# A change to a kernel

A Trainium2 kernel in raw Bass. Each change is traced through the code before it is run; then its result is given, and at the end why.

## The inputs

From the reference program:

~~~python
kernel_name = 'mk_flamingo_gated_d2_seqx_r8_8b44d5'
~~~

The reference program's inputs, by name, type and shape:

~~~text
x: float32 [8, 128, 256]
ctx_2048: float32 [8, 128, 256]
g_xattn: float32 [2]
g_ffn: float32 [2]
L0_xattn_ssm_kernel: float32 [16, 256]
L0_xattn_D: float32 [16]
L0_ffn_gate_w: float32 [32, 256]
L0_ffn_w_gate_up: float32 [32, 256, 352]
L0_ffn_w_down: float32 [32, 176, 256]
L0_ffn_ws_gate_up: float32 [256, 704]
L0_ffn_ws_down: float32 [352, 256]
L1_xattn_encoding: float32 [2, 1, 1, 256, 8]
L1_xattn_Wq: float32 [128, 128]
L1_xattn_bq: float32 [128]
L1_xattn_Wk: float32 [128, 128]
L1_xattn_bk: float32 [128]
L1_xattn_Wv: float32 [128, 128]
L1_xattn_bv: float32 [128]
L1_xattn_Wm: float32 [128, 128]
L1_xattn_bm: float32 [128]
L1_ffn_router_w: float32 [256, 8]
L1_ffn_Wa: float32 [8, 256, 128]
L1_ffn_Wb: float32 [8, 128, 256]
~~~

## The kernel

This version passes the check below. Parts that the changes do not touch are left out, as marked.

~~~python
from contextlib import ExitStack
import concourse.bass as bass
from concourse import mybir
F32 = mybir.dt.float32
BF16 = mybir.dt.bfloat16
I32 = mybir.dt.int32
ALU = mybir.AluOpType
ACT = mybir.ActivationFunctionType
AX = mybir.AxisListType.X
B, S, L = 8, 128, 256
P = 128
LB = L // P
T = B * S
NH, HD = 16, 8
# ... lines 15 to 19 left out
SLOTC = 64
KT0 = E0 * SLOTC // P
SH = 2 * INTER
SHF = [(0, 128), (128, 128), (256, 96)]
# ... lines 24 to 32 stand in the diff
    with es:
        def sb(name, shape, dt=F32):
            return es.enter_context(nc.sbuf_tensor(name, shape, dt))
        def sem(name):
            return es.enter_context(nc.semaphore(name))
# ... lines 38 to 44 stand in the diff
        XNT = CTX[:, :, :].rearrange("p b l -> p (b l)").rearrange("p (k t) -> p k t", k=LB)
        R1 = sb("R1", [P, 8192])
        R2 = sb("R2", [P, 16384])
        V9 = sb("V9", [P, LB, B, NH, HD + 1])
# ... lines 49 to 52 left out
        WG = sb("WG", [P, NRING, LB, 2 * INTER])
        WD = sb("WD", [HI, NRING, 2, L])
        IDF = sb("IDF", [P, P])
# ... lines 56 to 58 left out
        WST = R1[:, 0:512].rearrange("p (w n) -> p w n", w=4)
        WT = sb("WT", [P, 4, P])
        PWT = sb("PWT", [P, 2, P])
        BST = R1[0:6, 512:640]
        BT = sb("BT", [P, 6])
        BVB = sb("BVB", [P, P])
        GW = sb("GW", [E0, L])
        GT = sb("GT", [P, LB, E0])
        RW = sb("RW", [P, LB, E1])
        GR = sb("GR", [P, 4])
        TGT = sb("TGT", [P, 4])
        STT = sb("STT", [P, B, 6])
        MV = sb("MV", [P, B, 2])
        RS = sb("RS", [P, B])
# ... lines 73 to 78 stand in the diff
        ENC = sb("ENC", [P, LB, 2, HD])
        IOT = sb("IOT", [P, CAP], F32)
        RM = sb("RM", [P, B, E0])
        LTG = sb("LTG", [P, NG, NG])
        PS = es.enter_context(nc.psum_tensor("PS", [P, 8, 512], F32))
        def r2(a, n, pat=None, **kw):
            v = R2[:, a:a + n]
            return v.rearrange(pat, **kw) if pat else v
# ... lines 87 to 93 left out
        def rope_views(base):
            return dict(a=base[:, 0:512], b=base[:, 512:1024],
                        parts=base[:, 1024:1792].bitcast(BF16).rearrange("p (s n) -> p s n", s=3))
        KR = rope_views(SA[:, :, :].rearrange("p s n -> p (s n)")[:, 0:1024 + 768])
        EB = SA[:, 2, 0:512].rearrange("p (k f c) -> p k f c", k=LB, f=2)
# ... lines 99 to 114 left out
        SC = small(256).rearrange("p (b e) -> p b e", b=B)
# ... lines 116 to 129 left out
        WS = sb("WS", [P, KT0])
        TH = sb("TH", [P, 2, 256])
        A1 = sb("A1", [P, 512])
        AT = sb("AT", [HI, 2, 2, 2, SLOTC])
# ... lines 134 to 162 stand in the diff
        EQ4 = small4(64).rearrange("p (b e) -> p b e", b=B)
        PF4 = small4(64).rearrange("p (b e) -> p b e", b=B)
        EX4 = small4(64).rearrange("p (b e) -> p b e", b=B)
        C4 = small4(8)
# ... lines 167 to 171 left out
        ld_ctx, ld_x, ld_ssm, ld_w, ld_enc, ld_g, ld_sh = (sem(n) for n in (
            "ld_ctx", "ld_x", "ld_ssm", "ld_w", "ld_enc", "ld_g", "ld_sh"))
        ld_exp = [sem(f"ld_exp{i}") for i in range(NRING)]
        kpad_out, ld_tt, const_ok, kpad_ok = (sem(n) for n in ("kpad_out", "ld_tt", "const_ok", "kpad_ok"))
# ... lines 176 to 179 left out
        kp_pe, kp_free, kp_parts, kp_out = sem("kp_pe"), sem("kp_free"), sem("kp_parts"), sem("kp_out")
        cast_in, cast_out = sem("cast_in"), sem("cast_out")
        enc_ok, f_ok = sem("enc_ok"), sem("f_ok")
        ln_var, ln_pow, ln_ok = sem("ln_var"), sem("ln_pow"), sem("ln_ok")
        ot_pe, ot_x = sem("ot_pe"), sem("ot_x")
        rows_out, zrow_out = sem("rows_out"), sem("zrow_out")
        xt_pe, xt_act = sem("xt_pe"), sem("xt_act")
        lg_pe, ss_ok, ex_ok, selb_ok, pos_pe = (sem(n) for n in ("lg_pe", "ss_ok", "ex_ok", "selb_ok", "pos_pe"))
        sh_pe, sh_th, sh_act = sem("sh_pe"), sem("sh_th"), sem("sh_act")
        oh_ok, oht_pe, oht_ok, ix_pe, ix_ok = (sem(n) for n in ("oh_ok", "oht_pe", "oht_ok", "ix_pe", "ix_ok"))
        xg_in = [sem(f"xg_in{i}") for i in range(4)]
        xb_pe, xb_act, gu_pe, th_ok, at_ok, y_pe, y_ok = (sem(n) for n in (
            "xb_pe", "xb_act", "gu_pe", "th_ok", "at_ok", "y_pe", "y_ok"))
# ... lines 193 to 208 stand in the diff
        def _(sp):
            sp.dma_start(CTX[:, :, :], ctx_in.rearrange("b s l -> s b l")).then_inc(ld_ctx, 16)
            sp.dma_start(KPAD[:, P:P + L], ssm).then_inc(ld_ssm, 16)
            sp.dma_start(DSK[:, :], dskip.rearrange("(h a) -> h a", a=1)).then_inc(ld_ssm, 16)
            sp.dma_start(X[:, :, :], x.rearrange("b s l -> s b l")).then_inc(ld_x, 16)
            sp.wait_ge(kpad_ok, 1)
            sp.dma_start(kpad_d.ap(), KPAD).then_inc(kpad_out, 16)
            sp.wait_ge(kpad_out, 16)
            tap = bass.AP(tensor=kpad_d, offset=1, ap=[[1, P], [P + L, NH], [1, L]])
            sp.dma_start(TT, tap).then_inc(ld_tt, 16)
# ... lines 219 to 221 left out
            for c in range(QC):
                sp.wait_ge(kp_parts, c + 1)
                sp.dma_start(kparts_d.ap().rearrange("s p n -> p s n")[:, :, c * 512:c * 512 + 512],
                             KR["parts"]).then_inc(kp_out, 16)
            sp.wait_ge(ln_ok, 2)
            sp.dma_start(rows_d.ap()[1:T + 1, :].rearrange("(b s) l -> s b l", b=B), XN[:, :, :])\
              .then_inc(rows_out, 16)
            for e in range(NRING, E0):
                sp.wait_ge(y_pe, (e - NRING) // 2 + 1)
                sp.dma_start(WG[:, e % NRING, :, :], wgu[e].rearrange("(k p) f -> p k f", p=P))\
# ... lines 232 to 271 stand in the diff
                  .then_inc(out_dma, 16)
            sp.wait_ge(out_dma, 32)
            sp.wait_ge(zrow_out, 16)
        @block.gpsimd
        def _(pool):
            n = [0]
            def done(ins):
                n[0] += 1
                ins.then_inc(pool_step, 1)
                pool.wait_ge(pool_step, n[0])
            done(pool.memset(IDF[:, :], 0.0))
# ... lines 283 to 317 stand in the diff
                    pool.wait_ge(conv_done, h - 3)
                head = KT[:, :, h * HD:h * HD + HD]
                pool.tensor_tensor(KV[:, h % 4, :].rearrange("p (k j i) -> p k j i", j=HD, i=HD),
                                   head.unsqueeze(3).to_broadcast([P, LB * B, HD, HD]),
# ... lines 322 to 339 left out
                if h == 7:
                    pool.iota(RH[:, :, :, 0], [[P, B], [0, KT0]], base=0, channel_multiplier=0,
                              allow_small_or_imprecise_dtypes=True).then_inc(const_ok, 1)
                    pool.iota(RH[:, :, :, 1], [[0, B], [0, KT0]], base=1, channel_multiplier=1,
                              allow_small_or_imprecise_dtypes=True).then_inc(const_ok, 1)
                    done(pool.memset(SELE[:, :, :], 0.0))
                    for s in range(3):
                        done(pool.affine_select(out=SELE[:, :, :], in_=SELE[:, :, :], compare_op=ALU.not_equal,
                                                fill=1.0, base=-s * E1, pattern=[[-1, E1], [0, P]],
                                                channel_multiplier=1))
                    pool.memset(V9[:, :, :, :, HD:HD + 1], 1.0).then_inc(const_ok, 1)
                if h == 9:
# ... lines 352 to 358 stand in the diff
            for k in range(KT0):
                if k >= 4:
                    pool.wait_ge(xb_pe, k - 3)
# ... lines 362 to 375 stand in the diff
            def job(dst, src):
                act.wait_ge(job_pe, jn[0] + 1)
                act.activation(dst, src, ACT.Copy).then_inc(job_act, 1)
# ... lines 379 to 381 left out
            def casts(parts, a, k, sem_in):
                for s in range(2):
                    act.wait_ge(cast_in, 2 * k + s + 1)
                    act.activation(parts[:, s, :], a, ACT.Copy).then_inc(cast_out, 1)
# ... lines 386 to 402 left out
            def turn_in(base):
                for g in range(4):
                    act.wait_ge(xt_pe, base + g + 1)
                    act.activation(XNT[:, g // 2, (g % 2) * 512:(g % 2) * 512 + 512], bank(6 + g % 2), ACT.Copy)\
                        .then_inc(xt_act, 1)
# ... lines 408 to 419 left out
            for k in range(KT0):
# ... lines 421 to 423 left out
                act.activation(XB[:, k % 2, :, :], PS[:, 1, 0:256], ACT.Copy).then_inc(xb_act, 1)
                act.wait_ge(oht_pe, k + 1)
                act.activation(OHT[:, k, :], PS[:, 6 + k % 2, :].bitcast(BF16), ACT.Copy).then_inc(oht_ok, 1)
# ... lines 427 to 429 left out
                act.activation(TH[0:HI, k % 2, :], PS[0:HI, 2 + k % 2, 0:256], ACT.Tanh, scale=0.5)\
                    .then_inc(th_ok, 1)
# ... lines 432 to 447 stand in the diff
            act.activation(CPT[:, :], PS[0:24, 3, :].bitcast(BF16), ACT.Copy).then_inc(ct_ok, 1)
            for u in range(2 * E1):
                act.wait_ge(cb_pe, u + 1)
                if u >= 2:
                    act.wait_ge(ae_ok, u - 1)
# ... lines 453 to 460 stand in the diff
                if jn[0] >= 2:
# ... lines 462 to 471 left out
            for g in range(4):
                lb, b0 = divmod(4 * g, B)
                job([turn(CR[:, b0 + i, lb, :], i * P) for i in range(4)])
            pe.wait_ge(ln_ok, 1)
            for g in range(4):
                lb, b0 = divmod(4 * g, B)
# ... lines 478 to 484 left out
            def conv(h):
# ... lines 486 to 490 left out
                b0 = 2 + 2 * (h % 2)
                pe.matmul(PS[:, b0, :], TT[:, h, 0:P], KV[:, h % 4, 0:512], start=True, stop=True)
# ... lines 493 to 505 stand in the diff
                for i in range(4):
                    fs.append(lambda bk_, i=i: pe.matmul(PS[:, bk_, i * P:i * P + P],
                                                         CTX[:, b0 + i, lb * P:lb * P + P], WT[:, 1, :],
                                                         start=True, stop=True))
                job(fs)
            for h in range(NH):
                conv(h)
# ... lines 513 to 519 stand in the diff
            for g in range(4):
# ... lines 521 to 525 left out
            def turn_in(base, wait_free):
                for g in range(4):
                    if g >= 2:
                        pe.wait_ge(xt_act, base + g - 1)
                    for i in range(4):
                        t = (g % 2) * 4 + i
                        last = pe.transpose(PS[:, 6 + g % 2, i * P:i * P + P],
                                            XN[:, t, (g // 2) * P:(g // 2) * P + P], IDF[:, :])
                    last.then_inc(xt_pe, 1)
# ... lines 535 to 630 left out
            for b in range(B):
# ... lines 632 to 634 left out
                for k in range(KT0):
                    if b == 0:
                        pe.wait_ge(y_ok, k + 1)
                    for s in range(3):
                        last = pe.matmul(o, OHT[:, k, b * P:b * P + P], Y[:, k, s, :], start=False,
# ... lines 640 to 665 stand in the diff
                    pe.wait_ge(p_ok, G - 1)
# ... lines 667 to 728 stand in the diff
                                     start=(k == 0), stop=(k == 1))
# ... lines 730 to 767 left out
        def _(dve):
            n = [0]
            def done(ins):
                n[0] += 1
                ins.then_inc(dve_step, 1)
# ... lines 773 to 803 stand in the diff
            for k in range(LB):
                ins = dve.tensor_copy(EB[:, k].rearrange("p f (d h) -> p f d h", h=NH),
                                      bc(ENC[:, k], [P, 2, HD, NH], 3))
            ins.then_inc(enc_ok, 1)
            def two(v):
                return v.rearrange("p (b n) -> p b n", b=2)
            def rope(c, R, bias, sem_pe, sem_free, sem_parts, out_wait, cast0, b0):
                dve.wait_ge(sem_pe, c + 1)
                if out_wait:
                    out_wait()
                dve.scalar_tensor_tensor(out=two(R["a"]), in0=two(PS[:, b0, :]), scalar=BT[:, bias:bias + 1],
                                         in1=bc(FQ[:, 0, :], [P, 2, L], 1), op0=ALU.add, op1=ALU.mult)
                dve.scalar_tensor_tensor(out=two(R["b"]), in0=two(PS[:, b0 + 1, :]), scalar=BT[:, bias + 1:bias + 2],
                                         in1=bc(FQ[:, 1, :], [P, 2, L], 1), op0=ALU.add, op1=ALU.mult)\
                    .then_inc(sem_free, 1)
                dve.wait_ge(sem_free, c + 1)
                dve.tensor_tensor(R["a"], R["a"], R["b"], ALU.add).then_inc(cast_in, 1)
                dve.wait_ge(cast_out, 2 * cast0 + 1)
                dve.tensor_tensor(R["a"], R["a"], R["parts"][:, 0, :], ALU.subtract).then_inc(cast_in, 1)
                dve.wait_ge(cast_out, 2 * cast0 + 2)
                dve.tensor_tensor(R["parts"][:, 2, :], R["a"], R["parts"][:, 1, :], ALU.subtract)\
                    .then_inc(sem_parts, 1)
# ... lines 826 to 828 left out
                def w():
                    if c >= 1:
                        dve.wait_ge(kp_out, 16 * c)
# ... lines 832 to 841 left out
            def zmul(h):
                dve.wait_ge(conv_done, h + 1)
                b0 = 2 + 2 * (h % 2)
# ... lines 845 to 858 left out
            for g in range(4):
                dve.wait_ge(ot_pe, g + 1)
                v = X[:, 2 * g:2 * g + 2, :].rearrange("p b l -> p (b l)")
                ins = dve.scalar_tensor_tensor(out=v, in0=PS[:, 2 + g, :], scalar=TGT[:, 0:1], in1=v,
# ... lines 863 to 869 stand in the diff
            done(dve.tensor_reduce(GS, LG.rearrange("p b (g k) -> p b g k", g=NG), AX, ALU.max))
            sh4 = [P, B, NG, NG]
            dve.tensor_tensor(C1, bc(GS, sh4, 2), bc(GS, sh4, 3), ALU.is_gt)
# ... lines 873 to 880 left out
            for b in range(B):
                ins = dve.max(M8[:, b, :], SC[:, b, :])
# ... lines 883 to 965 left out
            for k in range(KT0):
                silu(k)
# ... lines 968 to 986 stand in the diff
                                  AX, ALU.max).then_inc(s_max, 1)
            def maxparts(b):
                dve.wait_ge(s_max, NH * (b + 1))
                if b >= 1:
                    dve.wait_ge(ms_ok, b)
                if b >= 1:
                    dve.wait_ge(mt_pe, b)
                m = MX.rearrange("p h m -> p (h m)")
                done(dve.tensor_scalar(MS[:, 0, :], m, -1.0, None, ALU.mult))
                done(dve.scalar_tensor_tensor(out=MXR, in0=m, scalar=-1.0, in1=MS[:, 0, :], op0=ALU.mult,
# ... lines 997 to 1060 stand in the diff
                                   bc(RS[:, :], s8, 2), ALU.mult))
            for b in range(B):
                ins = dve.max(M84[:, b, :], LG4[:, b, :])
# ... lines 1064 to 1066 left out
            dve.tensor_tensor(LG4, LG4, bc(M84[:, :, 0], s8, 2), ALU.subtract).then_inc(ss4_ok, 1)
# ... lines 1068 to 1119 left out
~~~

## The check

Each version is built for the chip and then run in the instruction-level simulator with its race detector on. The run must end, and the outputs must be finite and agree with the reference within bounds. A version can fail by a data race, a semaphore race, a deadlock, NaN or inf, wrong values, a read of memory that it has not written, or a refusal by the build. The simulator fills memory that was never written with NaN and refuses most reads of bytes that still belong to an earlier tile.

## Change 1, to the kernel above

~~~diff
--- before.py
+++ after.py
@@ -24,9 +24,10 @@
 NRING = 6
 E1, RANK, TOPK1 = 8, 128, 2
 EPS = 1e-5
-TERMS = [(0, 0), (0, 1), (1, 0), (0, 2), (2, 0), (1, 1)]
-NT = len(TERMS) * HD
+NT = 9 * HD
 SROWS = NT + 3
+UN = NH // 2
+LEAD = 11
 def build(nc, x, ctx_in, g_xattn, g_ffn, ssm, dskip, gate_w, wgu, wdn, wsgu, wsdn, enc,
           wq, bq, wk, bk, wv, bv, wm, bm, rw, wa, wb, out):
     es = ExitStack()
@@ -38,7 +39,7 @@
         kpad_d = nc.dram_tensor("kpad_d", [NH, P + L], F32, kind="Internal")
         rows_d = nc.dram_tensor("rows_d", [T + 1, L], F32, kind="Internal")
         kparts_d = nc.dram_tensor("kparts_d", [3, P, T * 2], BF16, kind="Internal")
-        qparts_d = nc.dram_tensor("qparts_d", [3, P, T * 2], BF16, kind="Internal")
+        qparts_d = nc.dram_tensor("qparts_d", [5, P, T * 2], BF16, kind="Internal")
         X = sb("X", [P, B, L])
         XN = sb("XN", [P, B, L])
         CTX = sb("CTX", [P, B, L])
@@ -73,6 +74,8 @@
         RSA = sb("RSA", [P, B])
         RSB = sb("RSB", [P, B])
         MH = sb("MH", [P, B])
+        NQ = sb("NQ", [P, B])
+        BMG = sb("BMG", [P, 1])
         KPAD = R1[0:NH, 640:640 + P + L]
         DSK = sb("DSK", [NH, 1])
         ZROW = sb("ZROW", [1, L])
@@ -134,29 +137,34 @@
         YR = sb("YR", [P, L])
         THS = R2[:, 8192:8192 + 1024].rearrange("p (s n) -> p s n", s=2)
         A1S = R2[:, 9216:9216 + 512]
-        KST = R1[:, 0:4096].bitcast(BF16).rearrange("p (s h n) -> p s h n", s=2, h=NH)
-        QST = R1[:, 4096:8192].bitcast(BF16).rearrange("p (s h n) -> p s h n", s=2, h=NH)
+        def stacks(r1, r2_):
+            return [r1.bitcast(BF16)[:, i * 4096:i * 4096 + 4096].rearrange("p (h n) -> p h n", h=NH)
+                    for i in range(2)] + [r2_.bitcast(BF16).rearrange("p (h n) -> p h n", h=NH)]
+        KST = stacks(R1[:, 0:4096], r2(8192, 2048))
+        QST = stacks(R1[:, 4096:8192], r2(10240, 2048))
         QR = rope_views(R2[:, 0:1792])
-        PE_ = r2(2048, 2048, "p (s h m n) -> p s h m n", s=2, h=2, m=LB)
-        MX = r2(4096, 32, "p (h m) -> p h m", h=NH)
-        MXR = r2(4128, 32)
-        MS = r2(4160, 48).bitcast(BF16).rearrange("p (s n) -> p s n", s=3)
-        MR = r2(4224, 64).bitcast(BF16)
-        RO = r2(4288, 32, "p (m h) -> p m h", m=LB)
-        ON = r2(4352, 256, "p (m d h) -> p m d h", m=LB, d=HD)
-        OT = r2(4608, 256)
-        TMP = r2(4864, 256)
-        WA = r2(8192, 2048, "p (e k r) -> p e k r", e=E1, k=LB)
-        WB = r2(10240, 2048, "p (e n) -> p e n", e=E1)
+        PX = r2(2048, 4096, "p (s h m n) -> p s h m n", s=4, h=2, m=LB)
+        MX = r2(6144, 32, "p (h m) -> p h m", h=NH)
+        MXR = r2(6176, 32)
+        MS = r2(6208, 48).bitcast(BF16).rearrange("p (s n) -> p s n", s=3)
+        MR = r2(6272, 64).bitcast(BF16)
+        RO = r2(6336, 32, "p (m h) -> p m h", m=LB)
+        ON = r2(6400, 256, "p (m d h) -> p m d h", m=LB, d=HD)
+        OT = r2(6656, 256)
+        TMP = r2(6912, 256)
+        SQ = r2(7168, 256)
+        OTS = r2(12288, 2048, "p (s q n) -> p s q n", s=2, q=NH // 4)
+        V32 = r2(14336, 2048, "p (s m h c) -> p s m h c", s=2, m=LB, h=NH)
+        WGF = WG[:, :, :, :].rearrange("p s k f -> p (s k f)")
+        WA = WGF[:, 0:2048].rearrange("p (e k r) -> p e k r", e=E1, k=LB)
+        WB = WGF[:, 2048:4096].rearrange("p (e n) -> p e n", e=E1)
         CB = r2(12288, 1024, "p (s n) -> p s n", s=2)
         AE = r2(13312, 1024, "p (s n) -> p s n", s=2)
-        SQ = r2(14336, 256)
         b4 = [14592]
         def small4(n):
             a = b4[0]
             b4[0] += n
             return r2(a, n)
-        NQ = small4(8)
         LG4 = small4(64).rearrange("p (b e) -> p b e", b=B)
         M84 = small4(64).rearrange("p (b e) -> p b e", b=B)
         GT4 = small4(64).rearrange("p (b e) -> p b e", b=B)
@@ -193,16 +201,19 @@
         mo_pe, mo_x = sem("mo_pe"), sem("mo_x")
         qp_pe, qp_free, qp_parts = sem("qp_pe"), sem("qp_free"), sem("qp_parts")
         qp_out = [sem(f"qp_out{c}") for c in range(B // 2)]
-        st_in = [sem(f"st_in{s}") for s in range(2)]
+        st_in = [sem(f"st_in{s}") for s in range(3)]
         kst_one = sem("kst_one")
         s_pe, s_max, ms_ok, mt_pe, mr_ok = (sem(n) for n in ("s_pe", "s_max", "ms_ok", "mt_pe", "mr_ok"))
         mrow_in, st_pe, p_ok, pv_pe = (sem(n) for n in ("mrow_in", "st_pe", "p_ok", "pv_pe"))
         on_ok, ont_pe, ot_ok, wm_pe, x3_ok = (sem(n) for n in ("on_ok", "ont_pe", "ot_ok", "wm_pe", "x3_ok"))
+        ots_ok, on_pe, tmp_ok, v32_ok, nq_ok, bmg_ok = (sem(n) for n in (
+            "ots_ok", "on_pe", "tmp_ok", "v32_ok", "nq_ok", "bmg_ok"))
         ld_ab, c_ok, ct_pe, ct_ok, sele_ok = (sem(n) for n in ("ld_ab", "c_ok", "ct_pe", "ct_ok", "sele_ok"))
         ss4_ok, ex4_ok = sem("ss4_ok"), sem("ex4_ok")
         cb_pe, cb_ok, a_pe, ae_ok, o_pe, o_ok, out_dma = (sem(n) for n in (
             "cb_pe", "cb_ok", "a_pe", "ae_ok", "o_pe", "o_ok", "out_dma"))
         QC = B // 2
+        QBANK = (6, 4, 0, 2)
         NJ = 16
         block = es.enter_context(nc.Block())
         @block.sync
@@ -232,40 +243,44 @@
                   .then_inc(ld_exp[e % NRING], 16)
                 sp.dma_start(WD[:, e % NRING, :, :], wdn[e].rearrange("(k p) n -> p k n", p=HI))\
                   .then_inc(ld_exp[e % NRING], 16)
-            sp.wait_ge(mo_x, 4)
+            sp.wait_ge(y_pe, KT0)
             sp.dma_start(WA, wa.rearrange("e (k p) r -> p e k r", p=P)).then_inc(ld_ab, 16)
             sp.dma_start(WB, wb.rearrange("e p n -> p e n")).then_inc(ld_ab, 16)
-            sp.wait_ge(kst_one, 1)
+            sp.wait_ge(kst_one, 2)
             def stack(b):
-                if b >= 2:
-                    sp.wait_ge(pv_pe, 8 * (b - 1))
-                for r, (qp, kp) in enumerate(TERMS):
-                    rows = slice(r * HD, r * HD + HD)
-                    for dst, src, part in ((KST, kparts_d, kp), (QST, qparts_d, qp)):
-                        sp.dma_start(dst[rows, b % 2, :, :],
-                                     src.ap()[part].rearrange("(d h) (b n) -> d h b n", h=NH, b=B)[:, :, b, :])\
-                          .then_inc(st_in[b % 2], 16)
+                if b >= 3:
+                    sp.wait_ge(pv_pe, (NH // 4) * (b - 2))
+                for r in range(3):
+                    rows = slice(3 * HD * r, 3 * HD * r + 3 * HD)
+                    for dst, src, part in ((KST, kparts_d, 0), (QST, qparts_d, r)):
+                        sp.dma_start(dst[b % 3][rows, :, :],
+                                     src.ap()[part:part + 3].rearrange("s (d h) (b n) -> (s d) h b n", h=NH, b=B)[:, :, b, :])\
+                          .then_inc(st_in[b % 3], 16)
             def maxrow(b):
                 sp.wait_ge(mr_ok, b + 1)
                 for s in range(3):
-                    sp.dma_start(QST[NT + s:NT + s + 1, b % 2, :, :].rearrange("p h (m n) -> p (h m) n", m=LB),
+                    sp.dma_start(QST[b % 3][NT + s:NT + s + 1, :, :].rearrange("p h (m n) -> p (h m) n", m=LB),
                                  MR[32 * s:32 * s + 32, :]).then_inc(mrow_in, 16)
             for c in range(QC):
                 sp.wait_ge(qp_parts, c + 1)
-                sp.dma_start(qparts_d.ap().rearrange("s p n -> p s n")[:, :, c * 512:c * 512 + 512],
-                             QR["parts"]).then_inc(qp_out[c], 16)
+                cols = slice(c * 512, c * 512 + 512)
+                sp.dma_start(qparts_d.ap().rearrange("s p n -> p s n")[:, 0:3, cols], QR["parts"]).then_inc(qp_out[c], 16)
+                sp.dma_start(qparts_d.ap().rearrange("s p n -> p s n")[:, 3:5, cols], QR["parts"][:, 0:2, :])\
+                  .then_inc(qp_out[c], 16)
                 if c == 0:
                     sp.wait_ge(kp_out, 16 * QC)
-                    sp.wait_ge(qp_out[0], 16)
-                    stack(0)
-                    stack(1)
+                if c < 2:
+                    sp.wait_ge(qp_out[c], 32)
+                    stack(2 * c)
+                    if c == 0:
+                        stack(1)
             maxrow(0)
             for b in range(B):
                 if b + 1 < B:
                     maxrow(b + 1)
-                if b + 2 < B:
-                    sp.wait_ge(qp_out[(b + 2) // 2], 16)
-                    stack(b + 2)
+                if b + 3 < B:
+                    sp.wait_ge(qp_out[(b + 3) // 2], 32)
+                    stack(b + 3)
             for c in range(2):
                 sp.wait_ge(o_ok, 2 * c + 2)
                 sp.dma_start(out.rearrange("b s l -> s b l")[:, 4 * c:4 * c + 4, :], X[:, 4 * c:4 * c + 4, :])\
@@ -283,35 +298,23 @@
             done(pool.affine_select(out=IDF[:, :], in_=IDF[:, :], compare_op=ALU.not_equal, fill=1.0,
                                     base=0, pattern=[[-1, P]], channel_multiplier=1))
             pool.tensor_copy(IDB[:, :], IDF[:, :]).then_inc(const_ok, 1)
-            for i, w in enumerate((wk, wv, wq, wm)):
-                pool.dma_start(WST[:, i, :], w).then_inc(ld_w, 16)
-            half = "(a t s) -> a t s"
-            for i, v in enumerate((bk, bq)):
-                pool.dma_start(BST[2 * i:2 * i + 1, :], v.rearrange("(a n) -> a n", a=1)).then_inc(ld_w, 16)
-                src = v.rearrange(half, t=2, s=NH)
-                dst = BST[2 * i + 1:2 * i + 2, :].rearrange("p (a t s) -> p a t s", t=2, s=NH)
-                for t in range(2):
-                    pool.dma_start(dst[:, :, t, :], src[:, 1 - t, :].rearrange("(o a) s -> o a s", o=1))\
-                        .then_inc(ld_w, 16)
-            pool.dma_start(BST[4:5, :], bv.rearrange("(a n) -> a n", a=1)).then_inc(ld_w, 16)
-            pool.dma_start(BST[5:6, :], bm.rearrange("(a n) -> a n", a=1)).then_inc(ld_w, 16)
-            pool.dma_start(BVB[:, :], bv.partition_broadcast(P)).then_inc(ld_w, 16)
-            pool.dma_start(GW[:, :], gate_w).then_inc(ld_w, 16)
-            pool.dma_start(RW[:, :, :], rw.rearrange("(k p) e -> p k e", p=P)).then_inc(ld_w, 16)
-            for f in range(2):
-                pool.dma_start(ENC[:, :, f, :], enc[f, 0, 0].rearrange("(k p) d -> p k d", p=P)).then_inc(ld_enc, 16)
-            pool.dma_start(GR[:, 0:2], g_xattn.partition_broadcast(P)).then_inc(ld_g, 16)
-            pool.dma_start(GR[:, 2:4], g_ffn.partition_broadcast(P)).then_inc(ld_g, 16)
+            pool.memset(MH[:, :], -0.5).then_inc(const_ok, 1)
             pool.dma_start(SHW[:, :, :], wsgu.rearrange("(k p) f -> p k f", p=P)).then_inc(ld_sh, 16)
             pool.dma_start(SHD[:, 0:2, :], wsdn[0:256, :].rearrange("(k p) n -> p k n", p=P)).then_inc(ld_sh, 16)
             pool.dma_start(SHD[0:96, 2, :], wsdn[256:352, :]).then_inc(ld_sh, 16)
-            pool.memset(MH[:, :], -0.5).then_inc(const_ok, 1)
-            def root():
-                root.k += 1
-                pool.wait_ge(ln_var, root.k)
-                pool.tensor_tensor(RSB[:, :], RSA[:, :], MH[:, :], ALU.pow).then_inc(ln_pow, 1)
-            root.k = 0
-            root()
+            rk = [0]
+            def root(a, z):
+                rk[0] += 1
+                pool.wait_ge(ln_var, rk[0])
+                pool.wait_ge(const_ok, 2)
+                r, v, t = RSB[:, a:z], RSA[:, a:z], RS[:, a:z]
+                done(pool.tensor_tensor(r, v, MH[:, a:z], ALU.pow))
+                done(pool.tensor_tensor(t, r, r, ALU.mult))
+                done(pool.tensor_tensor(t, t, v, ALU.mult))
+                done(pool.tensor_scalar(t, t, -0.5, 1.5, ALU.mult, ALU.add))
+                pool.tensor_tensor(t, t, r, ALU.mult).then_inc(ln_pow, 1)
+                pool.wait_ge(ln_pow, rk[0])
+            root(0, B)
             pool.wait_ge(job_act, 4)
             for h in range(NH):
                 if h >= 4:
@@ -352,7 +355,7 @@
                     pool.memset(OH[:, :, :, CAP:SLOTC], 0.0).then_inc(const_ok, 1)
                     done(pool.memset(ZROW[:, :], 0.0))
                     pool.dma_start(rows_d.ap()[0:1, :], ZROW[:, :]).then_inc(zrow_out, 16)
-            root()
+            root(0, B)
             pool.wait_ge(ix_ok, 1)
             pool.wait_ge(rows_out, 16)
             pool.wait_ge(zrow_out, 16)
@@ -362,14 +365,50 @@
                 pool.indirect_dma_start(XG[:, k % 4, :], None, rows_d.ap(),
                                         bass.IndirectOffsetOnAxis(ap=IX[:, k:k + 1], axis=0))\
                     .then_inc(xg_in[k % 4], 16)
-            root()
             pool.wait_ge(oht_pe, KT0)
             pool.wait_ge(ix_pe, 1)
-            pool.memset(KST[0:64, :, :, :], 1.0).then_inc(kst_one, 1)
-            root()
-            root()
+            for i in range(2):
+                pool.memset(KST[i][64:96, :, :], 1.0).then_inc(kst_one, 1)
+                pool.wait_ge(kst_one, i + 1)
+            for c in range(QC):
+                root(2 * c, 2 * c + 2)
+                if c == QC - 1:
+                    pool.memset(KST[2][64:96, :, :], 1.0).then_inc(kst_one, 1)
+                    pool.wait_ge(kst_one, 3)
+                    done(pool.memset(V32, 0.0))
+            for b in range(B + 1):
+                if b < B:
+                    if b >= 2:
+                        pool.wait_ge(pv_pe, (NH // 4) * (b - 1))
+                    for m in range(LB):
+                        ins = pool.tensor_copy(V32[:, b % 2, m, :, 0:HD + 1], V9[:, m, b, :, :])
+                    ins.then_inc(v32_ok, 1)
+                if b >= 1:
+                    pool.wait_ge(tmp_ok, b)
+                    pool.tensor_tensor(X[:, b - 1, :], X[:, b - 1, :], TMP, ALU.add).then_inc(x3_ok, 1)
+                    root(b - 1, b)
+            root(0, B)
         @block.scalar
         def _(act):
+            for i, w in enumerate((wk, wv, wq, wm)):
+                act.dma_start(WST[:, i, :], w).then_inc(ld_w, 16)
+            half = "(a t s) -> a t s"
+            for i, v in enumerate((bk, bq)):
+                act.dma_start(BST[2 * i:2 * i + 1, :], v.rearrange("(a n) -> a n", a=1)).then_inc(ld_w, 16)
+                src = v.rearrange(half, t=2, s=NH)
+                dst = BST[2 * i + 1:2 * i + 2, :].rearrange("p (a t s) -> p a t s", t=2, s=NH)
+                for t in range(2):
+                    act.dma_start(dst[:, :, t, :], src[:, 1 - t, :].rearrange("(o a) s -> o a s", o=1))\
+                       .then_inc(ld_w, 16)
+            act.dma_start(BST[4:5, :], bv.rearrange("(a n) -> a n", a=1)).then_inc(ld_w, 16)
+            act.dma_start(BST[5:6, :], bm.rearrange("(a n) -> a n", a=1)).then_inc(ld_w, 16)
+            act.dma_start(BVB[:, :], bv.partition_broadcast(P)).then_inc(ld_w, 16)
+            act.dma_start(GW[:, :], gate_w).then_inc(ld_w, 16)
+            act.dma_start(RW[:, :, :], rw.rearrange("(k p) e -> p k e", p=P)).then_inc(ld_w, 16)
+            act.dma_start(GR[:, 0:2], g_xattn.partition_broadcast(P)).then_inc(ld_g, 16)
+            act.dma_start(GR[:, 2:4], g_ffn.partition_broadcast(P)).then_inc(ld_g, 16)
+            for f in range(2):
+                act.dma_start(ENC[:, :, f, :], enc[f, 0, 0].rearrange("(k p) d -> p k d", p=P)).then_inc(ld_enc, 16)
             act.wait_ge(ld_g, 32)
             act.activation(TGT[:, :], GR[:, :], ACT.Tanh).then_inc(act_step, 1)
             jn = [0]
@@ -432,16 +471,54 @@
             for c in range(QC):
                 casts(QR["parts"], QR["a"], QC + c, None)
             sc = 1.0 / float(HD) ** 0.5
+            act.wait_ge(bmg_ok, 1)
+            def exps(G):
+                act.wait_ge(st_pe, G + 1)
+                if G >= 4:
+                    act.wait_ge(pv_pe, (G - 4) // 2 + 1)
+                act.activation(PX[:, G % 4].rearrange("p h m n -> p (h m n)"),
+                               PS[:, 2 * (G % 2):2 * (G % 2) + 2, :].rearrange("p a n -> p (a n)"),
+                               ACT.Exp, scale=sc).then_inc(p_ok, 1)
+            def heads4(Q):
+                b, q = divmod(Q, NH // 4)
+                act.wait_ge(pv_pe, Q + 1)
+                if b >= 2:
+                    act.wait_ge(on_pe, 2 * b - 2)
+                act.activation(OTS[:, b % 2, q, :], PS[:, 6, 0:L], ACT.Copy).then_inc(ots_ok, 1)
+            def turned(b):
+                act.wait_ge(ont_pe, b + 1)
+                if b >= 1:
+                    act.wait_ge(wm_pe, b)
+                act.activation(OT, PS[:, 7, 0:L], ACT.Copy).then_inc(ot_ok, 1)
+            def gated(b):
+                act.wait_ge(wm_pe, b + 1)
+                if b >= 1:
+                    act.wait_ge(x3_ok, b)
+                act.activation(TMP, PS[:, 7, L:2 * L], ACT.Identity, bias=BMG[:, 0:1], scale=TGT[:, 1:2])\
+                    .then_inc(tmp_ok, 1)
+            def xturned(b):
+                act.wait_ge(xt_pe, 4 + b + 1)
+                act.activation(XNT[:, :, b * P:b * P + P], PS[:, 7, 0:L].rearrange("p (k t) -> p k t", k=LB), ACT.Copy)\
+                    .then_inc(xt_act, 1)
+                if b >= 1:
+                    act.wait_ge(nq_ok, b)
+                act.activation(SQ, XN[:, b, :], ACT.Square, accum_out=NQ[:, b:b + 1]).then_inc(nq_ok, 1)
             for b in range(B):
-                for g in range(NH // 2):
-                    G = b * (NH // 2) + g
-                    act.wait_ge(st_pe, G + 1)
-                    if G >= 2:
-                        act.wait_ge(pv_pe, G - 1)
-                    act.activation(PE_[:, G % 2].rearrange("p h m n -> p (h m n)"),
-                                   PS[:, 2 * (G % 2):2 * (G % 2) + 2, :].rearrange("p a n -> p (a n)"),
-                                   ACT.Exp, scale=sc).then_inc(p_ok, 1)
-            turn_in(4)
+                for g in range(UN):
+                    exps(b * UN + g)
+                    if g % 2 == 0 and b * UN + g > 0:
+                        heads4((b * UN + g) // 2 - 1)
+                    if b >= 2 and g == 0:
+                        xturned(b - 2)
+                    if b >= 1 and g == 3:
+                        turned(b - 1)
+                    if b >= 1 and g == 4:
+                        gated(b - 1)
+            heads4(B * NH // 4 - 1)
+            xturned(B - 2)
+            turned(B - 1)
+            gated(B - 1)
+            xturned(B - 1)
             act.wait_ge(ss4_ok, 1)
             act.activation(EX4, LG4, ACT.Exp).then_inc(ex4_ok, 1)
             act.wait_ge(ct_pe, 1)
@@ -453,8 +530,6 @@
                 act.activation(CB[:, u % 2, :], bank(6 + u % 2), ACT.Copy).then_inc(cb_ok, 1)
         @block.tensor
         def _(pe):
-            def f32r(v):
-                return v
             pe.wait_ge(const_ok, 1)
             jn = [0]
             def job(parts, waits=()):
@@ -493,13 +568,12 @@
                 pe.matmul(PS[:, b0 + 1, :], TT[:, h, P:L], KV[:, h % 4, 0:512], start=True, stop=False)
                 pe.matmul(PS[:, b0 + 1, :], TT[:, h, 0:P], KV[:, h % 4, 512:1024], start=False, stop=True)\
                     .then_inc(conv_done, 1)
-            def rope_mm(c, w, src, k0, sem_pe, sem_free, b0):
-                if c >= 1:
+            def rope_mm(c, w, src, sem_pe, sem_free, b0):
+                if c >= 1 and sem_free is not None:
                     pe.wait_ge(sem_free, c)
                 rhs = src[:, 2 * c:2 * c + 2, :].rearrange("p b n -> p (b n)")
                 pe.matmul(PS[:, b0, :], WT[:, w, :], rhs, start=True, stop=True)
                 pe.matmul(PS[:, b0 + 1, :], PWT[:, w // 2, :], rhs, start=True, stop=True).then_inc(sem_pe, 1)
-            vj = [0]
             def vproj(g):
                 lb, b0 = divmod(4 * g, B)
                 fs = []
@@ -513,7 +587,7 @@
                 if h == 1:
                     pe.wait_ge(f_ok, 4)
                 if 1 <= h and h % 3 == 1 and h // 3 < QC:
-                    rope_mm(h // 3, 0, CTX, 0, kp_pe, kp_free, 6)
+                    rope_mm(h // 3, 0, CTX, kp_pe, kp_free, 6)
                 if h >= 1 and h % 3 == 2 and h // 3 < 4:
                     vproj(h // 3)
             pe.wait_ge(ol_done, NH)
@@ -640,26 +714,30 @@
                                          stop=(k == KT0 - 1 and s == 2))
                 if b % 2 == 1:
                     last.then_inc(mo_pe, 1)
-            pe.wait_ge(ln_ok, 3)
-            for c in range(QC):
-                rope_mm(c, 2, XN, QC, qp_pe, qp_free, 6)
+                    if b >= 3:
+                        pe.wait_ge(ln_ok, 2 + b // 2)
+                        rope_mm(b // 2 - 1, 2, XN, qp_pe, None, QBANK[b // 2 - 1])
+            pe.wait_ge(ln_ok, 2 + QC)
+            rope_mm(QC - 1, 2, XN, qp_pe, None, QBANK[QC - 1])
             pe.wait_ge(qp_free, QC)
             def smax(H):
                 b, h = divmod(H, NH)
                 if h == 0:
-                    pe.wait_ge(st_in[b % 2], 16 * 2 * len(TERMS) * (b // 2 + 1))
+                    pe.wait_ge(st_in[b % 3], 16 * 6 * (b // 3 + 1))
                 if H >= 2:
                     pe.wait_ge(s_max, H - 1)
                 for m in range(LB):
-                    last = pe.matmul(PS[:, 4 + H % 2, m * L:m * L + L], QST[0:NT, b % 2, h, m * P:m * P + P],
-                                     KST[0:NT, b % 2, h, :], start=True, stop=True)
+                    last = pe.matmul(PS[:, 4 + H % 2, m * L:m * L + L], QST[b % 3][0:NT, h, m * P:m * P + P],
+                                     KST[b % 3][0:NT, h, :], start=True, stop=True)
                 last.then_inc(s_pe, 1)
             def maxturn(b):
                 pe.wait_ge(ms_ok, b + 1)
+                if b >= 2:
+                    pe.wait_ge(tmp_ok, b - 1)
                 pe.transpose(PS[0:96, 7, 0:64].bitcast(BF16), MS.rearrange("p s n -> p (s n)"), IDB[:, :])\
                     .then_inc(mt_pe, 1)
             def scores(G):
-                b, g = divmod(G, NH // 2)
+                b, g = divmod(G, UN)
                 if g == 0:
                     pe.wait_ge(mrow_in, 48 * (b + 1))
                 if G >= 2:
@@ -667,62 +745,84 @@
                 for hh in range(2):
                     for m in range(LB):
                         last = pe.matmul(PS[:, 2 * (G % 2) + hh, m * L:m * L + L],
-                                         KST[0:SROWS, b % 2, 2 * g + hh, m * P:m * P + P],
-                                         QST[0:SROWS, b % 2, 2 * g + hh, :], start=True, stop=True)
+                                         KST[b % 3][0:SROWS, 2 * g + hh, m * P:m * P + P],
+                                         QST[b % 3][0:SROWS, 2 * g + hh, :], start=True, stop=True)
                 last.then_inc(st_pe, 1)
-            def values(G):
-                b, g = divmod(G, NH // 2)
-                pe.wait_ge(p_ok, G + 1)
-                if g == 0 and b >= 1:
-                    pe.wait_ge(on_ok, b)
-                for hh in range(2):
-                    h = 2 * g + hh
-                    for n in range(LB):
-                        for m in range(LB):
-                            c = (n * NH + h) * (HD + 1)
-                            last = pe.matmul(PS[:, 6, c:c + HD + 1], PE_[:, G % 2, hh, m, n * P:n * P + P],
-                                             V9[:, m, b, h, :], start=(m == 0), stop=(m == 1))
+            def values(Q):
+                b, q = divmod(Q, NH // 4)
+                pe.wait_ge(p_ok, 2 * Q + 2)
+                if q == 0:
+                    pe.wait_ge(v32_ok, b + 1)
+                if Q >= 1:
+                    pe.wait_ge(ots_ok, Q)
+                for m in range(LB):
+                    for j in range(4):
+                        last = pe.matmul(PS[32 * j:32 * j + 32, 6, 0:L], V32[:, b % 2, m, 4 * q + j, :],
+                                         PX[:, (2 * Q + j // 2) % 4, j % 2, m, :], start=(m == 0), stop=(m == 1))
                 last.then_inc(pv_pe, 1)
+            def back(b, n):
+                pe.wait_ge(ots_ok, (NH // 4) * (b + 1))
+                if n == 1:
+                    pe.wait_ge(on_ok, 2 * b + 1)
+                elif b >= 2:
+                    pe.wait_ge(xt_act, 4 + b - 1)
+                if n == 0 and b + 1 < B:
+                    pe.wait_ge(mr_ok, b + 2)
+                for q in range(NH // 4):
+                    last = pe.transpose(PS[:, 7, q * P:q * P + P], OTS[:, b % 2, q, n * P:n * P + P], IDF[:, :])
+                last.then_inc(on_pe, 1)
             def outturn(b):
-                pe.wait_ge(on_ok, b + 1)
-                pe.wait_ge(mr_ok, min(b + 2, B))
-                if b >= 1:
-                    pe.wait_ge(x3_ok, b)
+                pe.wait_ge(on_ok, 2 * b + 2)
                 for n in range(LB):
                     last = pe.transpose(PS[:, 7, n * P:n * P + P], ON[:, n].rearrange("p d h -> p (d h)"), IDF[:, :])
                 last.then_inc(ont_pe, 1)
             def project(b):
                 pe.wait_ge(ot_ok, b + 1)
                 pe.matmul(PS[:, 7, 256:512], WT[:, 3, :], OT, start=True, stop=True).then_inc(wm_pe, 1)
-            for h in range(NH):
-                smax(h)
-            maxturn(0)
+            def xturn(b):
+                pe.wait_ge(ln_ok, 3 + QC + b)
+                if b + 2 < B:
+                    pe.wait_ge(mr_ok, b + 3)
+                if b == B - 1:
+                    pe.wait_ge(tmp_ok, B)
+                for k in range(LB):
+                    last = pe.transpose(PS[:, 7, k * P:k * P + P], XN[:, b, k * P:k * P + P], IDF[:, :])
+                last.then_inc(xt_pe, 1)
+            q = list(range(B * NH))
+            for _ in range(2 * LEAD):
+                smax(q.pop(0))
+                if q[0] == NH:
+                    maxturn(0)
             for b in range(B):
-                nxt = b + 1 < B
-                q = [(b + 1) * NH + h for h in range(NH)] if nxt else []
-                for g in range(NH // 2):
-                    G = b * (NH // 2) + g
+                for g in range(UN):
+                    G = b * UN + g
                     scores(G)
-                    for _ in range(3):
+                    for _ in range(2):
                         if q:
                             smax(q.pop(0))
-                    if g == 1 and b >= 1:
-                        outturn(b - 1)
-                    if g >= 1:
-                        values(G - 1)
-                    if g == 2 and b >= 1:
-                        project(b - 1)
-                    if g == 6 and nxt:
-                        if b >= 1:
-                            pe.wait_ge(x3_ok, b)
+                    if g == 5 and b + 1 < B:
                         maxturn(b + 1)
-                values(b * (NH // 2) + NH // 2 - 1)
+                    if g % 2 == 0 and G > 0:
+                        values(G // 2 - 1)
+                    if g == 0 and b >= 2:
+                        xturn(b - 2)
+                    if b >= 1:
+                        if g == 1:
+                            back(b - 1, 0)
+                        if g == 2:
+                            back(b - 1, 1)
+                        if g == 3:
+                            outturn(b - 1)
+                        if g == 4:
+                            project(b - 1)
+            values(B * NH // 4 - 1)
+            xturn(B - 2)
+            back(B - 1, 0)
+            back(B - 1, 1)
             outturn(B - 1)
             project(B - 1)
-            pe.wait_ge(ln_ok, 4)
-            pe.wait_ge(x3_ok, B)
-            turn_in(4, None)
-            pe.wait_ge(xt_act, 8)
+            xturn(B - 1)
+            pe.wait_ge(xt_act, 4 + B)
             for b in range(B):
                 for k in range(LB):
                     last = pe.matmul(PS[:, 2, b * E1:b * E1 + E1], XNT[:, k, b * P:b * P + P], RW[:, k, :],
@@ -773,31 +873,33 @@
                 dve.wait_ge(dve_step, n[0])
             def bc(v, shape, axis):
                 return v.unsqueeze(axis).to_broadcast(shape)
-            def layernorm(k):
-                for b in range(B):
+            lk = [0]
+            def stats(bs):
+                for b in bs:
                     ins = dve.bn_stats(STT[:, b, :], X[:, b, :])
                 done(ins)
-                for b in range(B):
+                for b in bs:
                     ins = dve.bn_aggr(MV[:, b, :], STT[:, b, :])
                 done(ins)
-                dve.tensor_scalar(RSA[:, :], MV[:, :, 1], EPS, None, ALU.add).then_inc(ln_var, 1)
-                dve.wait_ge(ln_pow, k)
-                done(dve.tensor_tensor(RS[:, :], RSB[:, :], RSB[:, :], ALU.mult))
-                done(dve.tensor_tensor(RS[:, :], RS[:, :], RSA[:, :], ALU.mult))
-                done(dve.tensor_scalar(RS[:, :], RS[:, :], -0.5, 1.5, ALU.mult, ALU.add))
-                done(dve.tensor_tensor(RS[:, :], RS[:, :], RSB[:, :], ALU.mult))
-                for b in range(B):
+                dve.tensor_scalar(RSA[:, bs[0]:bs[-1] + 1], MV[:, bs[0]:bs[-1] + 1, 1], EPS, None, ALU.add)\
+                    .then_inc(ln_var, 1)
+            def apply(bs):
+                lk[0] += 1
+                dve.wait_ge(ln_pow, lk[0])
+                for b in bs:
                     ins = dve.tensor_scalar(XN[:, b, :], X[:, b, :], MV[:, b, 0:1], RS[:, b:b + 1],
                                             ALU.subtract, ALU.mult)
                 ins.then_inc(ln_ok, 1)
+            def layernorm(bs=range(B)):
+                stats(bs)
+                apply(bs)
             dve.wait_ge(ld_ctx, 16)
             dve.tensor_copy(CR, CTX[:, :, :].rearrange("p b (k n) -> p b k n", k=LB)[:, :, :, ::-1]).then_inc(cr_ok, 1)
             done(dve.memset(KPAD[:, 0:P], 0.0))
             dve.wait_ge(ld_ssm, 32)
             dve.tensor_tensor(KPAD[:, P:P + 1], KPAD[:, P:P + 1], DSK[:, :], ALU.add).then_inc(kpad_ok, 1)
             dve.wait_ge(ld_x, 16)
-            dve.wait_ge(const_ok, 2)
-            layernorm(1)
+            layernorm()
             dve.wait_ge(ld_enc, 32)
             even = ENC[:, :, 1, :].rearrange("p k (a t) -> p k a t", t=2)[:, :, :, 0]
             done(dve.tensor_scalar(even, even, -1.0, None, ALU.mult))
@@ -863,7 +965,7 @@
                                                op0=ALU.mult, op1=ALU.add)
                 ins.then_inc(ot_x, 1)
             dve.wait_ge(ot_x, 4)
-            layernorm(2)
+            layernorm()
             dve.wait_ge(lg_pe, 1)
             dve.wait_ge(const_ok, 10)
             done(dve.tensor_copy(LG.rearrange("p b e -> p (b e)"), PS[:, 0, 0:256]))
@@ -968,19 +1070,22 @@
                 if k >= 1:
                     yout(k - 1)
             yout(KT0 - 1)
-            for g in range(4):
+            def qrope(c):
+                def w():
+                    if c >= 1:
+                        dve.wait_ge(qp_out[c - 1], 32)
+                rope(c, QR, 2, qp_pe, qp_free, qp_parts, w, QC + c, QBANK[c])
+            dve.wait_ge(rows_out, 16)
+            dve.tensor_scalar(BMG[:, :], BT[:, 5:6], TGT[:, 1:2], None, ALU.mult).then_inc(bmg_ok, 1)
+            for g in range(QC):
                 dve.wait_ge(mo_pe, g + 1)
                 v = X[:, 2 * g:2 * g + 2, :].rearrange("p b l -> p (b l)")
                 dve.scalar_tensor_tensor(out=v, in0=PS[:, g, :], scalar=TGT[:, 2:3], in1=v,
                                          op0=ALU.mult, op1=ALU.add).then_inc(mo_x, 1)
-            dve.wait_ge(mo_x, 4)
-            dve.wait_ge(rows_out, 16)
-            layernorm(3)
+                dve.wait_ge(mo_x, g + 1)
+                layernorm(range(2 * g, 2 * g + 2))
             for c in range(QC):
-                def w():
-                    if c >= 1:
-                        dve.wait_ge(qp_out[c - 1], 16)
-                rope(c, QR, 2, qp_pe, qp_free, qp_parts, w, QC + c, 6)
+                qrope(c)
             def rowmax(H):
                 dve.wait_ge(s_pe, H + 1)
                 dve.tensor_reduce(MX[:, H % NH, :], PS[:, 4 + H % 2, :].rearrange("p (m n) -> p m n", m=LB),
@@ -997,64 +1102,54 @@
                                               op1=ALU.subtract))
                 done(dve.tensor_copy(MS[:, 1, :], MXR))
                 dve.tensor_tensor(MS[:, 2, :], MXR, MS[:, 1, :], ALU.subtract).then_inc(ms_ok, 1)
+            def maxcopy(b):
                 dve.wait_ge(mt_pe, b + 1)
                 if b >= 1:
                     dve.wait_ge(mrow_in, 48 * b)
                 dve.tensor_copy(MR[0:96, :], PS[0:96, 7, 0:64].bitcast(BF16)).then_inc(mr_ok, 1)
-            def normal(b):
-                dve.wait_ge(pv_pe, (NH // 2) * (b + 1))
-                if b >= 1:
+            def normal(b, m):
+                dve.wait_ge(on_pe, 2 * b + m + 1)
+                if b >= 1 and m == 0:
                     dve.wait_ge(ont_pe, b)
-                o = PS[:, 6, 0:LB * NH * (HD + 1)].rearrange("p (m h d) -> p m h d", m=LB, h=NH)
-                done(dve.reciprocal(RO, o[:, :, :, HD]))
-                for m in range(LB):
-                    ins = dve.tensor_tensor(ON[:, m], o[:, m, :, 0:HD].rearrange("p h d -> p d h"),
-                                            bc(RO[:, m, :], [P, HD, NH], 1), ALU.mult)
-                ins.then_inc(on_ok, 1)
-            def turned(b):
-                dve.wait_ge(ont_pe, b + 1)
-                if b >= 1:
-                    dve.wait_ge(wm_pe, b)
-                dve.tensor_copy(OT, PS[:, 7, 0:256]).then_inc(ot_ok, 1)
-            def residual(b):
-                dve.wait_ge(wm_pe, b + 1)
-                if b >= 1:
-                    dve.wait_ge(x3_ok, b)
-                done(dve.tensor_scalar(TMP, PS[:, 7, 256:512], BT[:, 5:6], TGT[:, 1:2], ALU.add, ALU.mult))
-                dve.tensor_tensor(X[:, b, :], X[:, b, :], TMP, ALU.add).then_inc(x3_ok, 1)
-            for h in range(NH):
-                rowmax(h)
-            maxparts(0)
+                o = PS[:, 7, :].rearrange("p (h c) -> p h c", h=NH)
+                done(dve.reciprocal(RO[:, m, :], o[:, :, HD]))
+                dve.tensor_tensor(ON[:, m], o[:, :, 0:HD].rearrange("p h d -> p d h"),
+                                  bc(RO[:, m, :], [P, HD, NH], 1), ALU.mult).then_inc(on_ok, 1)
+            q = list(range(B * NH))
+            for _ in range(2 * LEAD):
+                rowmax(q.pop(0))
+                if q[0] == NH:
+                    maxparts(0)
+                    maxcopy(0)
             for b in range(B):
-                q = [(b + 1) * NH + h for h in range(NH)] if b + 1 < B else []
-                for g in range(NH // 2):
-                    for _ in range(3):
+                for g in range(UN):
+                    if g == 5 and b + 1 < B:
+                        maxparts(b + 1)
+                    for _ in range(2):
                         if q:
                             rowmax(q.pop(0))
-                    if g == 0 and b >= 1:
-                        normal(b - 1)
-                    if g == 1 and b >= 1:
-                        turned(b - 1)
-                    if g == 2 and b >= 1:
-                        residual(b - 1)
-                    if g == 6 and b + 1 < B:
-                        maxparts(b + 1)
-            normal(B - 1)
-            turned(B - 1)
-            residual(B - 1)
+                    if g == 5 and b + 1 < B:
+                        maxcopy(b + 1)
+                    if b >= 1:
+                        if g == 1:
+                            normal(b - 1, 0)
+                        if g == 2:
+                            normal(b - 1, 1)
+                        if g == 6:
+                            dve.wait_ge(x3_ok, b)
+                            stats([b - 1])
+                        if g == 7:
+                            apply([b - 1])
+            normal(B - 1, 0)
+            normal(B - 1, 1)
             dve.wait_ge(x3_ok, B)
-            layernorm(4)
-            dve.wait_ge(ln_ok, 4)
-            for b in range(B):
-                done(dve.tensor_tensor_reduce(SQ, XN[:, b, :], XN[:, b, :], 1.0, 0.0, ALU.mult, ALU.add,
-                                              NQ[:, b:b + 1]))
-            done(dve.tensor_scalar(NQ, NQ, 1e-24, None, ALU.max))
-            dve.tensor_copy(RSA[:, :], NQ).then_inc(ln_var, 1)
-            dve.wait_ge(ln_pow, 5)
-            done(dve.tensor_tensor(RS[:, :], RSB[:, :], RSB[:, :], ALU.mult))
-            done(dve.tensor_tensor(RS[:, :], RS[:, :], NQ, ALU.mult))
-            done(dve.tensor_scalar(RS[:, :], RS[:, :], -0.5, 1.5, ALU.mult, ALU.add))
-            done(dve.tensor_tensor(RS[:, :], RS[:, :], RSB[:, :], ALU.mult))
+            stats([B - 1])
+            apply([B - 1])
+            dve.wait_ge(nq_ok, B)
+            dve.wait_ge(ln_ok, 2 + QC + B)
+            dve.tensor_scalar(RSA[:, :], NQ[:, :], 1e-24, None, ALU.max).then_inc(ln_var, 1)
+            lk[0] += 1
+            dve.wait_ge(ln_pow, lk[0])
             dve.wait_ge(lg_pe, 2)
             s8 = [P, B, E1]
             done(dve.tensor_tensor(LG4, PS[:, 2, 0:64].rearrange("p (b e) -> p b e", b=B),
~~~

### Trace

1. The hunks in order, without judgement.
 - Constants: `NT = 9 * HD` = 72, `SROWS` = 75, `UN` = 8, `LEAD` = 11; `TERMS` goes.
 - `qparts_d` has five slots; `NQ` and `BMG` become SBUF tensors.
 - The R2 map changes: `KST` and `QST` have three slots each (slot 2 at R2 8192 and 10240), and there are `PX`, `OTS`, `V32`; `WA` and `WB` move onto `WG`.
 - Semaphores: `st_in` has three entries; `ots_ok`, `on_pe`, `tmp_ok`, `v32_ok`, `nq_ok`, `bmg_ok` are new.
 - SP: new `stack`, `maxrow` and query stores; `kst_one` is awaited at 2.
 - Pool: weight loads move to ACT; `root(a, z)` does the whole refinement; `KST` memsets, `V32` copies and residual adds are added.
 - ACT: `exps`, `heads4`, `turned`, `gated`, `xturned`.
 - PE: query rope moves into the `for b in range(B)` loop of the expert outputs, its last call right after that loop, with `QBANK`; `values`, `back`, `outturn`, `project`, `xturn` use banks 6 and 7.
 - DVE: layernorm split into `stats`/`apply`, `normal` per half, `maxcopy` apart from `maxparts`.

2. Query parts. For each c two DMAs add 16 to `qp_out[c]`, and both SP and DVE wait for 32, the full sum. `stack(b)` issues 3 rows x 2 tensors = 6 DMAs, 96 on `st_in[b % 3]`; `smax` waits `16 * 6 * (b // 3 + 1)`. For b=3 the wait is 192, and stack(3) is issued only after `pv_pe` >= 4, which PE raises after consuming slot 0's first 96. The counts do not mix, and this closes.

3. Stack deadlock? The lead is 22 `smax`, so loop b=1 at g=5 reaches H = 22 + 16 + 10 = 48, the first of batch 3. stack(3) needs `pv_pe` 4, from values(3) at G=8, loop b=1 g=0. It also follows maxrow(1) on SP, whose `mr_ok` 2 comes from maxturn(1) at loop b=0 g=5. Both precede smax(48). The same offset repeats for b=2 (H=64 at g=5, values(7) at G=16). There is no cycle.

4. Row maxima. At loop b=0 g=5, DVE has popped 22 + 10 = 32 rowmaxes, so `dve.wait_ge(s_max, NH * (b + 1))` for maxparts(1), 32, is met. PE issues smax(32), smax(33), then maxturn(1), and DVE does maxparts, two rowmaxes, then maxcopy. smax(33) needs `s_max` 32, already reached, so the order works out. maxturn(2) waits `tmp_ok` 1, which gated(0) raises at ACT g=4 of the same loop. Closed.

5. QBANK. rope_mm(0) uses banks 6 and 7 after b=3, rope_mm(1) banks 4 and 5 after b=5. rope_mm(2) writes banks 0 and 1 after `ln_ok` 5, so DVE's `mo_x` reads of banks 0 and 1 are past. rope_mm(3) writes 2 and 3 after `ln_ok` 6, past all four. No overlap with the residual reads.

6. Is the memset of `KST[2]` ordered with stack(2)? Pool does `pool.memset(KST[2][64:96, :, :], 1.0).then_inc(kst_one, 1)` only after root(6, 8), the third increment. SP waits `sp.wait_ge(kst_one, 2)`, which slots 0 and 1 satisfy. stack(2) writes rows 48..71 of KST[2] with r=2, so rows 64..71 are written by both.
 What precedes stack(2) is `qp_out[1]` at 32, from `qp_parts` 2, from DVE's qrope(1). DVE reaches that after apply of c=3, which waits for the `ln_pow` that Pool raises before this memset. `qp_pe`, the ACT casts and the stores carry nothing from Pool after that point. So no chain puts the memset before the DMA; if it landed late it would replace key parts with 1.0. In time the memset probably runs while two ropes are worked, but nothing states it. Two writers of the same bytes are unordered: a data race.

7. Bank 7 through `xturn` and `back`. turn_in(0) leaves `xt_act` at 4, as PE's last `pe.wait_ge(xt_act, 4 + B)` agrees, so xturned(i) brings it to 5 + i. Loop b runs xturn(b-2) at g=0 and back(b-1, 0) at g=1. xturn writes `PS[:, 7, 0:256]`, ACT's xturned reads those columns, and back writes columns 0..511. So back(a, 0), with a = b-1, needs xturned(a-1), count 4 + a. Its line is `elif b >= 2: pe.wait_ge(xt_act, 4 + b - 1)`, one less: it covers xturned(a-2).

8. Does another wait cover it? Take loop b=2. xturn(0) at g=0; at g=1 scores(17) waits `p_ok` 16, exps(15). back(1, 0) has argument 1, so no `xt_act` wait at all; it waits `ots_ok` 8 and `mr_ok` 3. ACT's order at g=0 is exps(16), heads4(7), xturned(0): `ots_ok` 8 is heads4(7), before xturned(0). `mr_ok` 3 is DVE's maxcopy(2), which depends on neither. The two smax calls depend on `s_max` only. Nothing orders the read of bank 7 before the write.

9. The tail is tighter. PE issues values(31), xturn(6), back(7, 0) back to back. back(7, 0) waits `ots_ok` 32, from heads4(31), and `xt_act` 10, xturned(5). ACT runs heads4(31) and then xturned(6), so PE is released just as the ACT read of bank 7 begins. The Trainium skill's PSUM page says that TensorE writes and ScalarE reads of one bank and quadrant at once raise a collision, with no stalling by the hardware. This overlap is therefore likely in time too, not only unordered on paper.

10. Remaining places. `heads4(Q)` waits `pv_pe` and PE's next values waits `ots_ok`, so bank 6 alternates properly. `PX` has four slots: exps(G) waits `pv_pe` (G-4)//2 + 1, covering values of G-4. V32 slot b%2 waits `pv_pe` 4*(b-1), all of batch b-2. `values` puts M=32 outputs at partitions 32j, legal column tiles. V32's channels above HD are zeroed by `done(pool.memset(V32, 0.0))`, so OTS holds finite zeros.
 TMP's next write waits `x3_ok`, and `WA` and `WB` wait `y_pe` at KT0. `NQ` is read after `nq_ok` B. root's scratch is `RS`, which apply reads after `ln_pow`; the `RSA` slices arrive before `ln_var`. These close.

11. Weighing. Two pairs have no order on any schedule: the KST[2] memset against stack(2)'s rows 64..71, met first, and xturned(i) against back(i+1, 0) in bank 7, from loop b=2 on. The second also comes close to a true bank collision at the tail. No cycle or illegal operand appeared in the printed lines. The forecast is a data race, reported at one of these two places.

Verdict before the run: it fails with a data race (chance of passing: 5 in 100).

### Result

The version failed with a data race.

~~~text
RaceCondition: Single-core race (core 0)
WRITE(R2) without proper synchronization with prior op WRITE(R2) which is Pool instruction #97, but this WRITE is only synchronized with Pool instructions through #96. The current op is SDMA packets on HWDGE queue of SP (qSPDynamicHW) engines 0,1,2,3,4,5,6,7,8,9,10,11 (#97 on engine 0).
Prior Instruction I-498 :  PL Memset wait:S[ln_pow]>=6 out=[dt.bfloat16@R2_set+2113536:[[32768, 32], [1, 4096]]] mode=Const constant=16256  update:S[kst_one]++1
Current Instruction I-189 :  SP DMACopy out=[dt.bfloat16@R2_set+1589248:[[32768, 24], [256, 16], [1, 256]]] in=[dt.bfloat16@kparts_d_set+512:[[2048, 384], [1, 1], [1, 256]]] queue=qSPDynamicHW mode=Copy oob_is_err=True cce_op=AluOpType.bypass single_packet=False ant_dge_precooked=False  update:S[st_in2]+=16
~~~

## Trying a fix

Step 6 found this. Pool #97 is the third kst_one memset, on KST[2]; the SP DMACopy updating st_in2 is stack(2)'s third key copy, 24 partitions. SP must await kst_one 3. The bank 7 slip of steps 7 to 9 is mended too.

~~~diff
--- before.py
+++ after.py
@@ -272,4 +272,5 @@
                 if c < 2:
                     sp.wait_ge(qp_out[c], 32)
+                    sp.wait_ge(kst_one, 2 + c)
                     stack(2 * c)
                     if c == 0:
@@ -765,6 +766,6 @@
                 if n == 1:
                     pe.wait_ge(on_ok, 2 * b + 1)
-                elif b >= 2:
-                    pe.wait_ge(xt_act, 4 + b - 1)
+                elif b >= 1:
+                    pe.wait_ge(xt_act, 4 + b)
                 if n == 0 and b + 1 < B:
                     pe.wait_ge(mr_ok, b + 2)
~~~

At c=1 SP now waits for the third memset, which needs only root(6, 8); DVE finishes that layernorm before any qrope, so no cycle arises. back(b, 0) waits for xturned(b - 1), whose transpose PE has already issued, in the loop and at the tail. Both counts are reachable. A further race hidden behind the first, likely in reused R2 regions or left-out lines, is the main remaining risk. Chance of passing: 72 in 100.

The patched version passed the check.

The pass confirms the forecast: the named pair is now ordered and no further fault was reported, though the patched version was not run on a chip. The patch cures the fault. At c = 0 the new wait for 2 repeats the one before the stacks and adds nothing; at c = 1 it is the wait that puts `stack(2)` behind the third memset. Nothing of the change is lost. The bank 7 hunk was not run alone, so its need rests on the code.

## Why change 1 failed

The rule is from the message: a write must be ordered behind the earlier write of the same bytes. A count that two earlier memsets already reach says nothing of a third. Before change 1, one memset covered all slots, so `sp.wait_ge(kst_one, 1)` sufficed.

The Trainium skill's overview calls unsynchronised access to one memory a real hazard. On a chip a memset landing late would replace key parts by 1.0; whether it lands late was not run.

The trace in hindsight. The forecast before the first run was right. Step 6 decided it: it named the memset, stack(2), the shared rows and the chain that stops just short of the memset.

Two remarks on timing are guesses, not run: "probably runs while two ropes are worked" in step 6 and "likely in time" in step 9. Step 10 on `WA` and `WB` leans on left-out lines that read `WG`.

The second fault, steps 7 to 9, recounts: back(7, 0) waited for 4 + 7 - 1 = 10, xturned(5), while xturned(6) makes 11. The run stopped before it could be reported. The patched version waits for `4 + b` from b = 1, so it lacks that fault.

To carry over. When a buffer gains a slot whose constant rows are filled by a later memset, check that each DMA that overlaps those rows is ordered behind that slot's own memset, by a wait that counts its increment or by another chain. A count that the earlier slots already satisfy does not give that order.
